# A change to a kernel

A Trainium2 kernel in raw Bass. Each change is traced through the code before it is run; then its result is given, and at the end why.

## The inputs

From the reference program:

~~~python
kernel_name = 'mk_xattn_ffn_d1_seqx_r4_1a51a3'
~~~

The reference program's inputs, by name, type and shape:

~~~text
x: float32 [4, 512, 512]
ctx_2048: float32 [4, 512, 512]
L0_xattn_Wh: float32 [4, 128, 128]
L0_xattn_wg_w: float32 [512, 512]
L0_xattn_wo_w: float32 [512, 512]
L0_xattn_gn_gamma: float32 [512]
L0_xattn_gn_beta: float32 [512]
L0_ffn_Wg: float32 [16, 512]
L0_ffn_W1: float32 [16, 352, 512]
L0_ffn_W3: float32 [16, 352, 512]
L0_ffn_W2: float32 [16, 512, 352]
L0_ffn_Ws1: float32 [704, 512]
L0_ffn_Ws3: float32 [704, 512]
L0_ffn_Ws2: float32 [512, 704]
~~~

## The kernel

This version passes the check below. Parts that the changes do not touch are left out, as marked.

~~~python
from contextlib import ExitStack
import concourse.bass as bass
from concourse import mybir
ALU = mybir.AluOpType
ACT = mybir.ActivationFunctionType
F32 = mybir.dt.float32
F32R = mybir.dt.float32r
BF16 = mybir.dt.bfloat16
I32 = mybir.dt.int32
U32 = mybir.dt.uint32
AX = mybir.AxisListType.X
P = 128
B, S, D = 4, 512, 512
H, HD = 4, 128
KT = D // P
ST = S // P
Q = 32
NQ = P // Q
TOK = B * S
NT = TOK // P
E, G, TOPG, TOPK = 16, 4, 2, 4
EG = E // G
INTER = 352
IC = 3
N_SHARED = 2
XR = 4
XG = 4
# ... lines 28 to 31 left out
WCOL = W13 + IC * D
NR = TOK * TOPK // P + E
# ... lines 34 to 48 left out
def pipeline(eng, tiles, parts, ramp=2, ring=2, each_pass=None):
    most = max(a for a, _ in parts)
    least = min(a for a, _ in parts)
    lo = min(max(0, ramp - least), tiles)
    hi = max(lo, tiles - max(0, most))
    hi -= (hi - lo) % ring
    def peeled(s):
        for ahead, fn in parts:
            t = s + ahead
            if 0 <= t < tiles:
                fn(t, t % ring, t // ring)
    for s in range(-max(0, most), lo):
        peeled(s)
    if hi > lo:
        with eng.Fori(0, (hi - lo) // ring) as j:
            if each_pass:
                each_pass(j)
            for u in range(ring):
                for ahead, fn in parts:
                    t = lo + u + ahead
# ... lines 69 to 85 stand in the diff
        while at < lo:
            peeled(at)
            at += 1
        if hi > lo:
            with eng.Fori(0, (hi - lo) // ring) as j:
# ... lines 91 to 100 stand in the diff
        at += 1
def xattn_moe(nc, x, heads, wg, wo, gn, wr, wexp, tables, qdecay, out):
    outer = ExitStack()
    with outer:
        def psum(name, shape, dt):
            return outer.enter_context(nc.psum_tensor(name, shape, dt))
        def sem(name):
            return outer.enter_context(nc.semaphore(name))
        def keep(name, shape, dt):
            return outer.enter_context(nc.sbuf_tensor(name, shape, dt))
# ... lines 111 to 115 left out
        with ExitStack() as parts:
            q_hi = parts.enter_context(nc.sbuf_tensor("q_hi", [P, B, S], F32R))
            q_lo = parts.enter_context(nc.sbuf_tensor("q_lo", [P, B, S], F32R))
            parts.enter_context(nc.sbuf_tensor("raw_keep", [P, WCOL - 2 * B * S + KT * D], F32))
# ... lines 120 to 127 left out
        with ExitStack() as early:
            def sb1(name, shape, dt):
                return early.enter_context(nc.sbuf_tensor(name, shape, dt))
# ... lines 131 to 143 left out
        with ExitStack() as routing:
            routing.enter_context(nc.sbuf_tensor("whi_first", [P, WCOL], F32))
            def sb4(name, shape, dt):
                return routing.enter_context(nc.sbuf_tensor(name, shape, dt))
# ... lines 148 to 157 left out
        with ExitStack() as late:
            late.enter_context(nc.sbuf_tensor("heads_keep", [P, KT * D + B * S + 2 * HCOL + AT_COL + HD + H * S + B + 2 * D], F32))
# ... lines 160 to 167 left out
        with ExitStack() as mid:
            def sb2(name, shape, dt):
                return mid.enter_context(nc.sbuf_tensor(name, shape, dt))
# ... lines 171 to 190 left out
        def sb3(name, shape, dt):
            return keep(name, shape, dt)
        xg = sb3("xg", [P, XG, D], F32)
        xhi = sb3("xhi", [P, 2, KT * P], F32R)
        xlo = sb3("xlo", [P, 2, KT * P], F32R)
        top8 = sb3("top8", [P, NT, 8], F32)
        top8f = sb3("top8f", [P, NT, 8], F32)
# ... lines 198 to 205 stand in the diff
        sloti = sb3("sloti", [P, NT * TOPK], I32)
        tabf = sb3("tabf", [1, NRP + E + 1 + NL], F32)
        order = sb3("order", [1, NRP + E + 1 + NL], I32)
        packf = sb3("packf", [1, NR // XG], F32)
        packed = sb3("packed", [1, NR // XG], I32)
# ... lines 211 to 216 stand in the diff
        ps = psum("ps", [P, 8, 512], F32)
        gate_d = nc.dram_tensor("gate_d", [TOK, D], F32, kind="Internal").ap()
# ... lines 219 to 224 stand in the diff
        x_loaded = [sem(f"x_loaded{r}") for r in range(XR)]
        cbf_ready, zero_ready, zeroed, y_zeroed = sem("cbf_ready"), sem("zero_ready"), sem("zeroed"), sem("y_zeroed")
        s1_stats, s1_aggr, s1_std, s1_rstd, s1_xn = (sem(f"s1_{n}") for n in ("stats", "aggr", "std", "rstd", "xn"))
        s1_tr = sem("s1_tr")
# ... lines 229 to 248 left out
        b_tr, b_xT, r_mm, r_ready = (sem(n) for n in ("b_tr", "b_xT", "r_mm", "r_ready"))
        xn_stored = [sem(f"xn_stored{r}") for r in range(XR)]
        rt, rt_low, rt_exp, rt_sel, rt_mm, rt_slots, rt_done = (sem(n) for n in ("rt", "rt_low", "rt_exp", "rt_sel", "rt_mm", "rt_slots", "rt_done"))
        raw_loaded = [sem(f"raw_loaded{p}") for p in range(2)]
        first_hi, first_lo, w_hi = (sem(n) for n in ("first_hi", "first_lo", "w_hi"))
        w13_ready, w2_ready = sem("w13_ready"), sem("w2_ready")
        xg_loaded = [sem(f"xg_loaded{r}") for r in range(XG)]
        x_tr = sem("x_tr")
# ... lines 257 to 262 stand in the diff
        scat_loaded = [sem(f"scat_loaded{r}") for r in range(XR)]
        scattered = [sem(f"scattered{r}") for r in range(XR)]
        gathered = [sem(f"gathered{r}") for r in range(GR)]
        comb = sem("comb")
# ... lines 267 to 272 left out
        def hold(eng, sem, value):
            if type(value) is not int:
                value = eng.snap(eng.to_reg(value))
            eng.wait_ge(c_loaded, 16)
            eng.wait_ge(sem, value)
# ... lines 278 to 280 left out
        def _(sp):
# ... lines 282 to 299 left out
            sp.dma_start(gn_sb[:, :, :], gn[None, :, :].to_broadcast([P, 2, D])).then_inc(w3_loaded, 16)
            sp.dma_start(wr_sb[:, :, :], wr.rearrange("(k p) n -> p k n", p=P)).then_inc(w3_loaded, 16)
            sp.wait_ge(zero_ready, 1)
            for c in range(NR // 8):
                sp.dma_start(xslot_d[c * 8 * P:(c + 1) * 8 * P, :].rearrange("(p r) n -> p r n", p=P),
                             zero[:, None, :].to_broadcast([P, 8, D])).then_inc(zeroed, 16)
            for c in range(NT * TOPK // 8, NR // 8):
                sp.dma_start(yslot_d[c * 8 * P:(c + 1) * 8 * P, :].rearrange("(p r) n -> p r n", p=P),
                             zero[:, None, :].to_broadcast([P, 8, D])).then_inc(y_zeroed, 16)
# ... lines 309 to 318 left out
            def store_xn(t, r, turn):
                sp.wait_ge(xn_ready, t + 1)
                sp.dma_start(rows(xn_d, t), xr[:, r, :]).then_inc(xn_stored[r], 16)
            def load_tile(base, src):
                def fn(t, r, turn):
                    sp.wait_ge(x_tr, base + t + 1)
                    blocks = rows(src, t).rearrange("(c i) (q n) -> i q c n", i=Q, q=NQ)
                    for q in range(NQ):
                        sp.dma_start(xg[q * Q:(q + 1) * Q, r, :].rearrange("i (c n) -> i c n", c=NQ),
                                     blocks[:, q, :, :]).then_inc(xg_loaded[r], 16)
                return fn
            def first_tiles(t, p, half):
                if 8 <= t < 8 + XG:
                    sp.wait_ge(gated, XG)
# ... lines 333 to 341 left out
            def store_y(t, r, turn):
                p = r % 2
                sp.wait_ge(y_out, 2 + NT + t + 1)
                sp.dma_start(rows(yslot_d, t), ysb[:, p, :]).then_inc(y_stored[p], 16)
            def store_out(t, r, turn):
                sp.wait_ge(y_out, 2 + NT + NR + t + 1)
                sp.wait_ge(comb, TOPK * (t + 1))
                sp.dma_start(rows(out, r * ST + turn), x1[:, t, :]).then_inc(out_stored[r % 2], 16)
            def load_scat(t, r, turn):
                if type(t) is not int or t >= XR:
                    sp.wait_ge(scattered[r], 16 * TOPK * turn)
                sp.dma_start(scat[:, r, :], rows(xn_d, t)).then_inc(scat_loaded[r], 16)
            pipeline(sp, NT, [(XG, next_tile), (3, load_scat)], ring=XG)
            sp.wait_ge(zeroed, 16 * (NR // 8))
            sp.wait_ge(rt_done, 1)
            def load_slots(t, r, turn):
                if type(t) is int and t < NL:
                    landed = sp.value_load(order[0:1, NRP + E + 1 + t:NRP + E + 2 + t], min_val=16 * TOPK, max_val=16 * TOPK * (NT // XR))
                    for i in range(XR):
                        hold(sp, scattered[i], landed)
                elif type(t) is int and t == NL:
# ... lines 363 to 371 stand in the diff
        def _(pool):
            def load_head(h):
                pool.wait_ge(s_mm, ST * (h - 1))
# ... lines 375 to 391 left out
            def at_remainder(h, j):
                blk = slice(AT_OFF[j], AT_OFF[j] + S - P * j)
                pool.wait_ge(at_high, ST * h + j + 1)
                pool.tensor_tensor(at_lo[:, blk], at_sb[:, blk], at_hi[:, blk].bitcast(F32), ALU.subtract).then_inc(at_rest, 1)
            def ctx_remainder(h):
                for b in range(B):
                    cols = slice(b * S, (b + 1) * S)
                    pool.wait_ge(c_high, B * h + b + 1)
                    pool.tensor_tensor(ctx_lo[:, cols], head_in[:, h % 2, cols], ctx_hi[:, cols].bitcast(F32), ALU.subtract).then_inc(c_rest, 1)
            def q_remainder(h):
                for b in range(B):
                    pool.wait_ge(q_high, B * h + b + 1)
                    pool.tensor_tensor(q_lo[:, b, :], q_sb[:, b, :], q_hi[:, b, :].bitcast(F32), ALU.subtract).then_inc(q_rest, 1)
            def first_gates():
# ... lines 406 to 408 left out
                pool.tensor_tensor(gate_gamma, gin[:, 0, :], gn_sb[:, 0, :], ALU.mult).then_inc(gate_affine, 1)
                pool.tensor_tensor(gate_beta, gin[:, 0, :], gn_sb[:, 1, :], ALU.mult).then_inc(gate_affine, 1)
                pool.sem_inc(o_gamma, 1)
                pool.sem_inc(o_beta, 1)
            def wo_remainder(h):
                pool.wait_ge(wo_high, h + 1)
                pool.tensor_tensor(wo_lo[:, h, :], wo_sb[:, h, :], wo_hi[:, h, :].bitcast(F32), ALU.subtract).then_inc(wo_low, 1)
# ... lines 416 to 432 left out
            pool.dma_start(raw[:, 0, :], wexp[0, :, :]).then_inc(raw_loaded[0], 16)
            def split(o, p, half, before):
                up, down = slice(0, W13), slice(W13, WCOL)
                hold(pool, raw_loaded[p], 16 * (half + 1))
                hold(pool, mm1, 2 + before)
                pool.tensor_copy(whi[:, p, up], raw[:, p, up]).then_inc(w_hi, 1)
                hold(pool, w_hi, 2 * o - 3)
                pool.tensor_tensor(wlo[:, p, up], raw[:, p, up], whi[:, p, up].bitcast(F32), ALU.subtract).then_inc(w13_ready, 1)
                hold(pool, mm2, before)
                pool.tensor_copy(whi[:, p, down], raw[:, p, down]).then_inc(w_hi, 1)
                hold(pool, w_hi, 2 * o - 2)
                pool.tensor_tensor(wlo[:, p, down], raw[:, p, down], whi[:, p, down].bitcast(F32), ALU.subtract).then_inc(w2_ready, 1)
            def next_raw(o, p):
                hold(pool, w13_ready, o + 1)
                hold(pool, w2_ready, o + 1)
                pool.dma_start(raw[:, p, :], wexp[bass.ds(o + 2, 1), :, :].rearrange("a p n -> p (a n)")).then_inc(raw_loaded[p], 16)
            def affine(t, p, half):
                hold(pool, o_normed, t + 1)
                pool.tensor_tensor(o_sb[:, bass.ds(t, 1), :], o_sb[:, bass.ds(t, 1), :], gn_sb[:, 0:1, :], ALU.mult).then_inc(o_gamma, 1)
                hold(pool, o_gamma, t + 1)
                pool.tensor_tensor(o_sb[:, bass.ds(t, 1), :], o_sb[:, bass.ds(t, 1), :], gn_sb[:, 1:2, :], ALU.add).then_inc(o_beta, 1)
            def first_low(t):
                pool.wait_ge(first_hi, t + 1)
                at = slice(t * PIECE, (t + 1) * PIECE)
                pool.tensor_tensor(wlo[:, 0, at], raw[:, 0, at], whi[:, 0, at].bitcast(F32), ALU.subtract).then_inc(first_lo, 1)
                if t == W13 // PIECE:
                    pool.wait_ge(first_lo, t + 1)
                    pool.sem_inc(w13_ready, 1)
            for t in range(1, NT):
                if t == B:
                    pool.wait_ge(wo_low, KT)
                    pool.wait_ge(o_mm, ST * H)
                    pool.dma_start(raw[:, 1, :], wexp[1, :, :]).then_inc(raw_loaded[1], 16)
# ... lines 466 to 470 left out
            pool.wait_ge(first_lo, NT)
            pool.sem_inc(w2_ready, 1)
            pool.wait_ge(gated, NT)
# ... lines 474 to 479 stand in the diff
            pool.wait_ge(zeroed, 16 * (NR // 8))
            for t in range(NT):
                if t == XR:
                    pool.wait_ge(rt_slots, 2)
                pool.wait_ge(mm1, 2 + (min(t + 2, NT) if t else 1))
# ... lines 485 to 493 left out
            pool.wait_ge(rt_done, 1)
            def tiles_through(o):
                return pool.value_load(order[0:1, bass.ds(o + NRP - 2, 1)], min_val=NT, max_val=NT + NR)
            def set_and_next(o, p, half):
                split(o + 2, p, half + 1, tiles_through(o + 2))
                if type(o) is int and o == 0:
                    pool.wait_ge(first_lo, 2 * NT)
                    pool.dma_start(raw[:, 1, :], wexp[3, :, :]).then_inc(raw_loaded[1], 16)
# ... lines 502 to 509 left out
            for t in range(NT):
                if 1 <= t < GR:
                    pool.wait_ge(gathered[t - 1], 16 * TOPK)
                if t >= GR:
                    pool.wait_ge(mm1, 2 + NT + NR + t - 2)
                    pool.wait_ge(comb, TOPK * (t - GR + 1))
# ... lines 516 to 520 left out
        def _(act):
            act.sem_inc(s1_gate, 2)
            act.sem_inc(y_out, 2)
# ... lines 524 to 526 left out
            def wg_split(ks):
                for k in ks:
                    act.wait_ge(w1_loaded[k], 16)
                    act.activation(wg_hi[:, k, :], wg_sb[:, k, :], ACT.Copy).then_inc(wg_high, 1)
# ... lines 531 to 538 left out
            def evac_1(t, p, half):
                act.wait_ge(s1_tr, XR + t + 1)
                act.wait_ge(s1_mm, t + 1)
                act.activation(xn_hi[:, p, :, :], ps[:, p, :], ACT.Copy).then_inc(s1_xT, 1)
# ... lines 543 to 571 left out
            def head(h, p, half):
# ... lines 573 to 578 left out
                for j in range(ST):
# ... lines 580 to 583 left out
                    if j == 1:
                        act.wait_ge(sum_mm, h + 1)
                        act.wait_ge(o_ready, ST * h)
                        act.activation(v_sum, ps[:, 6, :], ACT.Copy).then_inc(sum_ready, 1)
# ... lines 588 to 623 left out
            def first_high(slot):
                def fn(t, p, half):
                    if slot and type(t) is int and t == 0:
                        act.wait_ge(raw_loaded[1], 16)
                    act.activation(whi[:, slot, bass.ds(t * PIECE, PIECE)], raw[:, slot, bass.ds(t * PIECE, PIECE)], ACT.Copy).then_inc(first_hi, 1)
                return fn
            def evac_a(t, p, half):
# ... lines 631 to 633 left out
                act.activation(xT[:, p, :, :], ps[:, p, :], ACT.Copy).then_inc(a_xT, 1)
            std_o(0)
            act.sem_inc(o_normed, 1)
# ... lines 637 to 644 left out
            def evac_b(t, p, half):
                act.wait_ge(b_tr, t + 1)
                if type(t) is not int or t >= 2:
                    act.wait_ge(r_mm, t - 1)
                act.activation(xT2[:, p, :, :], ps[:, 4 + p, :], ACT.Copy).then_inc(b_xT, 1)
            def std_3(t, p, half):
                act.wait_ge(l_aggr, t + 1)
# ... lines 652 to 657 stand in the diff
                return fn
            def x_high(base):
                def fn(t, p, half):
                    act.wait_ge(x_tr, XG + base + t + 1)
                    act.wait_ge(mm1, base + t + 1)
                    act.activation(xhi[:, p, :], ps[:, p, :], ACT.Copy).then_inc(x_hi, 1)
                return fn
            def keep_tile(t, p):
                act.wait_ge(r_mm, t + 1)
                act.activation(logits[:, bass.ds(t, 1), :], ps[:, 6 + p:7 + p, 0:E], ACT.Copy).then_inc(r_ready, 1)
# ... lines 668 to 676 left out
            pipeline(act, NT, [(1, evac_on), (4, norm_ahead), (0, std_late), (0, std_3), (-2, evac_b_on), (0, first_high(0)), (-3, keep_logits), (0, early)])
            act.activation(sg[:, 0:1], const[:, C_EPS:C_EPS + 1], ACT.Silu).then_inc(warm, 1)
# ... lines 679 to 681 left out
            x_high(0)(1, 1, 0)
            keep_tile(NT - 2, 0)
            keep_tile(NT - 1, 1)
            act.wait_ge(warm, 2)
# ... lines 686 to 697 stand in the diff
            def x_high_on(t, p, half):
                if type(t) is not int or t >= 2:
                    x_high(0)(t, p, half)
            def silu_on(t, p, half):
                if type(t) is not int or t >= 1:
                    silu_g(0)(t, p, half)
            def second_high(t, p, half):
# ... lines 705 to 707 left out
                    if 0 <= i < NT:
                        first_high(1)(i, p, half)
            def exponents(t, p, half):
                if type(t) is int and t == 5:
# ... lines 712 to 720 stand in the diff
            pe.sem_inc(s1_mm, 2)
            pe.sem_inc(mm1, 2)
            pe.wait_ge(zero_ready, 1)
            for i in range(3):
                pe.matmul(ps[:, 7, :], zero[:, 0:P], zero[:, :], start=True, stop=True)
            pe.wait_ge(c_loaded, 16)
            def transposes(dst, src, n, done):
                for k in range(n):
                    mm = pe.transpose(dst[:, k * P:(k + 1) * P], src[:, k * P:(k + 1) * P], ident)
                mm.then_inc(done, 1)
# ... lines 731 to 870 left out
            def router(t, r, turn):
# ... lines 872 to 875 left out
                elif t == 0:
                    pe.wait_ge(o_ready, ST * H)
                for k in range(KT):
                    mm = pe.matmul(ps[:, 6 + p, 0:E], xT2[:, p, k, :], wr_sb[:, k, :], start=(k == 0), stop=(k == KT - 1))
                mm.then_inc(r_mm, 1)
# ... lines 881 to 897 stand in the diff
                            c = (2 * k + m) * INTER
                            xh, xl = xhi[:, p, k * P:(k + 1) * P], xlo[:, p, k * P:(k + 1) * P]
                            wh, wl = whi[:, a, c:c + INTER], wlo[:, a, c:c + INTER]
                            pe.matmul(ps[:, 2 + m, 0:INTER], xh, wh, start=(k == 0), stop=False)
                            pe.matmul(ps[:, 2 + m, 0:INTER], xh, wl, start=False, stop=False)
                            mm = pe.matmul(ps[:, 2 + m, 0:INTER], xl, wh, start=False, stop=(k == KT - 1))
                    if 1 in halves:
                        mm.then_inc(mm1, 1)
                return fn
            def first(t, place):
# ... lines 908 to 930 left out
            def down(base, which):
                def fn(t, r, turn):
                    p = r % 2
# ... lines 934 to 947 stand in the diff
                        mm = pe.matmul(ps[:, 5 + p, :], hl, wh, start=False, stop=(k == IC - 1))
                    mm.then_inc(mm2, 1)
                return fn
            def tr_h(base):
                def fn(t, p, half):
                    if base == 0 and type(t) is int and t == 0:
# ... lines 954 to 960 stand in the diff
                words[:] = [pe.value_load(packed[0:1, bass.ds(j + i, 1)], min_val=0, max_val=32 ** XG - 1) for i in range(2)]
            def routed(t, entry):
                if type(t) is int:
                    need = pe.value_load(order[0:1, t:t + 1], min_val=2, max_val=E + 1)
                else:
                    need = words[entry // XG] // 32 ** (entry % XG) % 32
                return bass.ds((need + 1) % 2, 1), need
            def last(t, place):
                return 1, NW
            def up_on(t, r, turn):
                if type(t) is int and t == 1:
                    up(0, first, (1,))(t, r, turn)
# ... lines 973 to 983 stand in the diff
                p = r % 2
                hold(dve, x_loaded[r], 16 * (turn + 1))
                dve.bn_stats(st1[:, p, :], xq[:, r, :]).then_inc(s1_stats, 1)
                hold(dve, s1_stats, t + 1)
                dve.bn_aggr(mv1[:, p, :], st1[:, p, :]).then_inc(s1_aggr, 1)
            def norm_1(t, r, turn):
# ... lines 990 to 993 left out
                dve.tensor_scalar(xq[:, r, :], xq[:, r, :], mv1[:, p, 0:1], sd1[:, p, 1:2], ALU.subtract, ALU.mult).then_inc(s1_xn, 1)
            def low_1(t, r, turn):
# ... lines 996 to 999 left out
                dve.tensor_tensor(xn_lo[:, p, :, :], ps[:, p, :].rearrange("p (k n) -> p k n", k=KT),
                                  xn_hi[:, p, :, :].bitcast(F32), ALU.subtract).then_inc(s1_xlo, 1)
            def wg_rest(k):
                dve.wait_ge(wg_high, k + 1)
                dve.tensor_tensor(wg_lo[:, k, :], wg_sb[:, k, :], wg_hi[:, k, :].bitcast(F32), ALU.subtract).then_inc(wg_low, 1)
# ... lines 1005 to 1021 left out
            dve.sem_inc(x_tr, XG)
# ... lines 1023 to 1027 left out
            def queries(h):
                dve.wait_ge(s_mm, ST * h)
                for b in range(B):
                    dve.wait_ge(q_mm, B * h + b + 1)
                    dve.tensor_tensor(q_sb[:, b:b + 1, :], ps[:, q_bank(h, b):q_bank(h, b) + 1, :], qdec[:, h:h + 1, :], ALU.mult).then_inc(q_ready, 1)
# ... lines 1033 to 1036 left out
            def scores(h):
                for j in range(ST):
                    dve.wait_ge(s_abs, ST * h + j + 1)
                    blk = at_sb[:, AT_OFF[j]:AT_OFF[j] + S - P * j]
                    dve.tensor_scalar(blk, blk, 1.0, 0.0, ALU.subtract, ALU.max).then_inc(at_max, 1)
# ... lines 1042 to 1105 left out
            last = H - 1
# ... lines 1107 to 1131 left out
            def second_low(t):
                dve.wait_ge(first_hi, NT + t + 1)
                at = slice(t * PIECE, (t + 1) * PIECE)
                dve.tensor_tensor(wlo[:, 1, at], raw[:, 1, at], whi[:, 1, at].bitcast(F32), ALU.subtract).then_inc(first_lo, 1)
# ... lines 1136 to 1144 left out
            def norm_x2(t, r, turn):
# ... lines 1146 to 1149 left out
                if type(t) is not int or t >= 2:
                    dve.wait_ge(b_tr, t - 1)
                if type(t) is not int or t >= XR:
                    dve.wait_ge(xn_stored[r], 16 * turn)
                dve.tensor_scalar(xr[:, r:r + 1, :], x1[:, bass.ds(t, 1), :], mv1[:, p, 0:1], sd1[:, p, 1:2],
                                  ALU.subtract, ALU.mult).then_inc(xn_ready, 1)
# ... lines 1156 to 1160 left out
            def h_mult(base):
                def fn(t, p, half):
                    dve.wait_ge(silu, base + t + 1)
                    dve.wait_ge(h_tr, base + t)
                    dve.tensor_tensor(hx[:, 0:INTER], ps[:, 3, 0:INTER], sg[:, :], ALU.mult).then_inc(h_ready, 1)
                return fn
            def x_turn(base):
                def fn(t, r, turn):
                    p = r % 2
                    dve.wait_ge(xg_loaded[r], 16 * NQ * (base // XG + turn + 1))
                    if base or type(t) is not int or t >= 2:
                        dve.wait_ge(x_lo, base + t - 1)
                    dve.transpose(ps[:, p, :], xg[:, r, :].rearrange("p (c k j) -> p k c j", c=NQ, k=KT)).then_inc(x_tr, 1)
                return fn
            def x_low(base):
                def fn(t, r, turn):
                    p = r % 2
                    dve.wait_ge(x_hi, base + t + 1)
# ... lines 1179 to 1188 stand in the diff
                dve.wait_ge(mm2, base + t + 1)
                dve.tensor_tensor(x1[:, bass.ds(t, 1), :], x1[:, bass.ds(t, 1), :], ps[:, 5 + p:6 + p, :], ALU.add).then_inc(y_out, 1)
              return fn
            mine = gsc[:, :, :, None].to_broadcast([P, NT, G, G])
# ... lines 1193 to 1210 left out
            def r_groups(q):
# ... lines 1212 to 1214 left out
                for t in range(PART * q, PART * (q + 1)):
                    last = dve.max(top8[:, t, :], masked[:, t, :])
                step(last)
            def r_indices(q):
                for t in range(PART * q, PART * (q + 1)):
                    last = dve.max_index(top8i[:, t, :], top8[:, t, :], masked[:, t, :])
# ... lines 1221 to 1249 left out
            def r_shifted():
                first = top8[:, :, 0:1]
                step(dve.tensor_tensor(score[:, :, :], logits[:, :, :], first.to_broadcast([P, NT, E]), ALU.subtract))
                dve.tensor_tensor(top8f[:, :, 0:TOPK], top8[:, :, 0:TOPK], first.to_broadcast([P, NT, TOPK]), ALU.subtract).then_inc(rt_low, 1)
# ... lines 1254 to 1272 left out
            def r_packed():
# ... lines 1274 to 1279 left out
                dve.tensor_copy(packed[:, :], packf[:, :]).then_inc(rt_done, 1)
# ... lines 1281 to 1296 left out
                    r_shifted()
                if t == 6:
                    r_weights()
            def x_turn_r(t, r, turn):
# ... lines 1301 to 1313 stand in the diff
                        second_low(i)
                if type(t) is int and t == NT - 3:
                    dve.wait_ge(first_lo, 2 * NT)
                    dve.sem_inc(w13_ready, 1)
                    dve.sem_inc(w2_ready, 1)
            def x_turn_on(t, r, turn):
                if type(t) is not int or t >= XG:
                    x_turn(0)(t, r, turn)
# ... lines 1322 to 1330 left out
            def between(t, r, turn):
# ... lines 1332 to 1342 left out
                if s == 16:
                    x_turn(0)(1, 1, 0)
                    r_experts(0)
                    x_low(0)(1, 1, 0)
            pipeline(dve, NT, [(2, gate_ahead), (1, low_on), (0, stats_late), (0, norm_x1), (-1, norm_x2), (-3, between)], ramp=NT, ring=XR)
            r_beaten(1)
            r_groups(1)
            dve.wait_ge(h_pad, 1)
            h_mult(0)(0, 0, 0)
            r_indices(1)
# ... lines 1353 to 1366 stand in the diff
                    for n in range(begin, end):
                        t, k = n // TOPK, n % TOPK
                        if k == 0:
                            dve.wait_ge(gathered[t % GR], 16 * TOPK * (t // GR + 1))
                        dve.wait_ge(y_out, issued["y_out"])
                        if n:
                            dve.wait_ge(comb, n)
                        dve.scalar_tensor_tensor(x1[:, t:t + 1, :], gath[:, t % GR, k:k + 1, :], top8[:, t:t + 1, k],
                                                 x1[:, t:t + 1, :], ALU.mult, ALU.add).then_inc(comb, 1)
                        issued["comb"] += 1
# ... lines 1377 to 1385 stand in the diff
    r = np.arange(P)
    c[:, C_ID:C_ID + P] = np.eye(P)
    c[:, C_UP:C_UP + P] = r[:, None] < r[None, :]
    c[:, C_ONE:C_ONE + P] = 1.0
    e = np.arange(E)
    c[:, C_IOTA:C_IOTA + E] = e
    c[:, C_CAP:C_CAP + E] = P * e
    c[:, C_LT:C_LT + E * E] = (e[None, :] < e[:, None]).reshape(-1)
# ... lines 1394 to 1401 left out
    c[:, C_KDEC:C_KDEC + H * ST] = key.reshape(H * ST, P).T
    return c, query.astype(np.float32)
def kernel(**inputs):
    import numpy as np
    import concourse.bacc as bacc
    from concourse.bass_utils import run_bass_kernel_spmd as run
    x = np.ascontiguousarray(inputs["x"]).reshape(TOK, D)
    ctxT = np.ascontiguousarray(inputs["ctx_2048"]).reshape(TOK, D).T.reshape(H, HD, TOK)
# ... lines 1410 to 1428 stand in the diff
              "tables_in": tables, "qdecay_in": qdecay}
    arrays = {n: np.ascontiguousarray(a) for n, a in arrays.items()}
    nc = bacc.Bacc("TRN2", target_bir_lowering=False, num_devices=1)
    aps = [nc.dram_tensor(n, a.shape, mybir.dt.from_np(a.dtype), kind="ExternalInput").ap() for n, a in arrays.items()]
    out = nc.dram_tensor("y_out", (B, S, D), F32, kind="ExternalOutput").ap()
    xattn_moe(nc, *aps, out.rearrange("b s d -> (b s) d"))
    r = run(nc, [arrays], core_ids=[0])
    return r.results[0]["y_out"]
~~~

## The check

Each version is built for the chip and then run in the instruction-level simulator with its race detector on. The run must end, and the outputs must be finite and agree with the reference within bounds. A version can fail by a data race, a semaphore race, a deadlock, NaN or inf, wrong values, a read of memory that it has not written, or a refusal by the build. The simulator fills memory that was never written with NaN and refuses most reads of bytes that still belong to an earlier tile.

## Change 1, to the kernel above

~~~diff
--- before.py
+++ after.py
@@ -69,17 +69,19 @@
                     fn(ring * j + t, t % ring, j + t // ring)
     for s in range(hi, tiles - min(0, least)):
         peeled(s)
-def stream(eng, phases, aheads, ring, ramp=2):
+def stream(eng, phases, ring, ramp=2):
+    aheads = [a for ph in phases for a, fn in ph[2]]
     most, least = max(aheads), min(aheads)
     starts = [sum(ph[0] for ph in phases[:i]) for i in range(len(phases) + 1)]
     def peeled(s):
-        for i, ahead in enumerate(aheads):
-            for p, (tiles, looped, fns, each_pass) in enumerate(phases):
+        for i in range(len(phases[0][2])):
+            for p, (tiles, looped, parts, each_pass) in enumerate(phases):
+                ahead, fn = parts[i]
                 t = s + ahead - starts[p]
-                if 0 <= t < tiles and fns[i]:
-                    fns[i](t, t % ring, t // ring)
+                if 0 <= t < tiles and fn:
+                    fn(t, t % ring, t // ring)
     at = -max(0, most)
-    for p, (tiles, looped, fns, each_pass) in enumerate(phases):
+    for p, (tiles, looped, parts, each_pass) in enumerate(phases):
         lo = starts[p] + min(max(0, ramp - least), tiles)
         hi = max(lo, starts[p] + tiles - max(0, most))
         hi = hi - (hi - lo) % ring if looped else lo
@@ -91,10 +93,10 @@
                 if each_pass:
                     each_pass(j)
                 for u in range(ring):
-                    for i, ahead in enumerate(aheads):
+                    for ahead, fn in parts:
                         t = lo - starts[p] + u + ahead
-                        if fns[i]:
-                            fns[i](ring * j + t, t % ring, j + t // ring)
+                        if fn:
+                            fn(ring * j + t, t % ring, j + t // ring)
             at = hi
     while at < starts[-1] - min(0, least):
         peeled(at)
@@ -198,8 +200,8 @@
         score = sb3("score", [P, NT, E], F32)
         total = sb3("total", [P, 2, NT], F32)
         hx = sb3("hx", [P, IC * P], F32)
-        hhi = sb3("hhi", [P, IC * P], F32R)
-        hlo = sb3("hlo", [P, IC * P], F32R)
+        hhi = [sb3("hhi", [P, IC * P], F32R)]
+        hlo = [sb3("hlo", [P, IC * P], F32R)]
         sg = sb3("sg", [P, INTER], F32)
         ntile = sb3("ntile", [P, 2, E], F32)
         slotf = sb3("slotf", [P, NT * TOPK], F32)
@@ -211,6 +213,10 @@
         ecmp = sb3("ecmp", [1, NR, E], F32)
         ysb = sb3("ysb", [P, 2, D], F32)
         scat = sb3("scat", [P, XR, D], F32)
+        hhi.append(sb3("hhi_odd", [P, IC * P], F32R))
+        hlo.append(sb3("hlo_odd", [P, IC * P], F32R))
+        hrow = sb3("hrow", [P, 2, IC * P], F32)
+        hblk = sb3("hblk", [P, XG, IC * P], F32)
         wo_sb = raw[:, 1, 0:KT * D].rearrange("p (k n) -> p k n", k=KT)
         gate_gamma, gate_beta = head_in[:, 0, 2 * S:3 * S], head_in[:, 0, 3 * S:4 * S]
         gath = raw[:, :, :].rearrange("p a n -> p (a n)")[:, 0:GR * TOPK * D].rearrange("p (r k n) -> p r k n", r=GR, k=TOPK)
@@ -219,6 +225,7 @@
         xn_d = nc.dram_tensor("xn_d", [TOK, D], F32, kind="Internal").ap()
         xslot_d = nc.dram_tensor("xslot_d", [NR * P, D], F32, kind="Internal").ap()
         yslot_d = nc.dram_tensor("yslot_d", [NR * P, D], F32, kind="Internal").ap()
+        h_d = nc.dram_tensor("h_d", [XG * P, IC * P], F32, kind="Internal").ap()
         qdec_loaded = sem("qdec_loaded")
         c_loaded, t_loaded, w3_loaded = sem("c_loaded"), sem("t_loaded"), sem("w3_loaded")
         w1_loaded = [sem(f"w1_loaded{c}") for c in range(KT)]
@@ -257,6 +264,8 @@
         x_hi, x_lo = sem("x_hi"), sem("x_lo")
         mm1 = sem("mm1")
         silu, h_ready, h_tr, h_hi, h_lo, h_pad = (sem(n) for n in ("silu", "h_ready", "h_tr", "h_hi", "h_lo", "h_pad"))
+        h_stored = [sem(f"h_stored{r}") for r in range(XG)]
+        h_loaded = [sem(f"h_loaded{r}") for r in range(XG)]
         mm2 = sem("mm2")
         y_out = sem("y_out")
         y_stored = [sem(f"y_stored{p}") for p in range(2)]
@@ -363,9 +372,26 @@
                     for i in range(XR):
                         sp.wait_ge(scattered[i], 16 * TOPK * (NT // XR))
                 load_tile(NT, xslot_d)(t, r, turn)
+            def store_h(t, r, turn):
+                if type(t) is int and t == NR - 1:
+                    return
+                hold(sp, h_ready, NT + t + 1)
+                if type(t) is not int or t >= XG:
+                    hold(sp, h_loaded[r], 16 * NQ * turn)
+                sp.dma_start(h_d[r * P:(r + 1) * P, :], hrow[:, r % 2, :]).then_inc(h_stored[r], 16)
+            def load_h(t, r, turn):
+                if type(t) is int and t == NR - 1:
+                    return
+                hold(sp, h_stored[r], 16 * (turn + 1))
+                if type(t) is not int or t >= XG:
+                    hold(sp, h_tr, NT + t - XG + 1)
+                blocks = h_d[r * P:(r + 1) * P, :].rearrange("(c i) (q n) -> i q c n", i=Q, q=NQ)
+                for q in range(NQ):
+                    sp.dma_start(hblk[q * Q:(q + 1) * Q, r, :].rearrange("i (c n) -> i c n", c=NQ),
+                                 blocks[:, q, :, :]).then_inc(h_loaded[r], 16)
             sp.wait_ge(y_zeroed, 16 * (NR - NT * TOPK) // 8)
-            stream(sp, [(NR, True, (load_slots, store_y, None), None),
-                        (NT, False, (load_tile(NT + NR, xn_d), None, store_out), None)], (XG, -1, -3), XG)
+            stream(sp, [(NR, True, [(0, store_h), (XG + 2, load_slots), (-3, store_y), (0, load_h)], None),
+                        (NT, False, [(0, None), (XG + 2, load_tile(NT + NR, xn_d)), (-4, store_out), (0, None)], None)], XG)
             for p in range(2):
                 sp.wait_ge(out_stored[p], 16 * (NT // 2))
         @block.gpsimd
@@ -474,6 +500,9 @@
             pool.memset(hx[:, :], 0.0).then_inc(h_pad, 1)
             for r in range(XR):
                 pool.wait_ge(xn_stored[r], 16 * (NT // XR))
+            pool.wait_ge(b_tr, NT)
+            pool.wait_ge(r_mm, NT)
+            pool.memset(hrow[:, :, :], 0.0).then_inc(h_pad, 1)
             pool.wait_ge(first_lo, NT)
             pool.dma_start(raw[:, 0, :], wexp[2, :, :]).then_inc(raw_loaded[0], 16)
             pool.wait_ge(rt_slots, 1)
@@ -652,6 +681,10 @@
                 act.activation(sd1[:, p, 0:1], mv1[:, p, 1:2], ACT.Sqrt, bias=const[:, C_EPS:C_EPS + 1]).then_inc(l_std, 1)
             def silu_g(base):
                 def fn(t, p, half):
+                    if base == NT and type(t) is int and t == NR - 1:
+                        act.wait_ge(silu, base + t)
+                        act.sem_inc(silu, 1)
+                        return
                     act.wait_ge(mm1, 2 + base + t + 1)
                     act.wait_ge(h_ready, base + t)
                     act.activation(sg[:, :], ps[:, 2, 0:INTER], ACT.Silu).then_inc(silu, 1)
@@ -686,12 +719,22 @@
             silu_g(0)(0, 0, 0)
             def h_high(base):
                 def fn(t, p, half):
+                    if base == NT and type(t) is int and t == NR - 1:
+                        return
                     act.wait_ge(h_tr, base + t + 1)
-                    act.wait_ge(mm2, base + t)
-                    act.activation(hhi[:, :], ps[:, 4, 0:IC * P], ACT.Copy).then_inc(h_hi, 1)
+                    if base or type(t) is not int or t >= 2:
+                        act.wait_ge(mm2, base + t - 1)
+                    act.activation(hhi[p][:, :], ps[:, 4, 0:IC * P], ACT.Copy).then_inc(h_hi, 1)
+                    if base == NT and type(t) is int and t == NR - 2:
+                        act.wait_ge(h_hi, base + t + 1)
+                        act.sem_inc(h_hi, 1)
                 return fn
             def y_evac(t, p, half):
                 act.wait_ge(mm2, NT + t + 1)
+                if type(t) is int and t == NR - 1:
+                    act.wait_ge(y_out, 2 + NT + t)
+                    act.sem_inc(y_out, 1)
+                    return
                 if type(t) is not int or t >= 2:
                     act.wait_ge(y_stored[p], 16 * half)
                 act.activation(ysb[:, p, :], ps[:, 5 + p, :], ACT.Copy).then_inc(y_out, 1)
@@ -712,9 +755,15 @@
                     act.wait_ge(rt_low, 1)
                     act.activation(score[:, :, :], score[:, :, :], ACT.Exp).then_inc(rt_exp, 1)
                     act.activation(top8f[:, :, 0:TOPK], top8f[:, :, 0:TOPK], ACT.Exp).then_inc(rt_exp, 1)
-            pipeline(act, NT, [(1, x_high_on), (0, silu_on), (0, h_high(0)), (0, second_high), (0, exponents)], ramp=12)
-            stream(act, [(NR, True, (x_high(NT), silu_g(NT), y_evac, h_high(NT)), None),
-                         (NT, True, (x_high(NT + NR), silu_g(NT + NR), None, h_high(NT + NR)), None)], (1, 0, -1, 0), 2)
+            def expert_high(t, p, half):
+                if type(t) is int and t >= NT - 2:
+                    x_high(NT)(t - NT + 2, p, 0)
+            def x_high_e(t, p, half):
+                if type(t) is not int or t >= 2:
+                    x_high(NT)(t, p, half)
+            pipeline(act, NT, [(1, x_high_on), (0, silu_on), (0, h_high(0)), (0, second_high), (0, exponents), (0, expert_high)], ramp=12)
+            stream(act, [(NR, True, [(0, silu_g(NT)), (-2, h_high(NT)), (2, x_high_e), (-3, y_evac)], None),
+                         (NT, True, [(0, silu_g(NT + NR)), (-1, h_high(NT + NR)), (2, x_high(NT + NR)), (0, None)], None)], 2)
         @block.tensor
         def _(pe):
             pe.sem_inc(s1_tr, XR)
@@ -881,17 +930,21 @@
             def up(base, which, halves=(0, 1)):
                 def fn(t, r, turn):
                     p = r % 2
-                    a, need = which(t, 2 + r)
+                    a, need = which(t, XG + (r + 2) % XG)
+                    two = base == NT and type(t) is int and t in (2, 3)
                     pe.wait_ge(x_lo, base + t + 1)
-                    if 1 in halves:
+                    if 1 in halves and not two:
                         pe.wait_ge(h_ready, base + t)
                     else:
                         pe.wait_ge(silu, base + t)
                     if base == NT and type(t) is int and t == NR - 1:
+                        pe.wait_ge(mm1, 2 + base + t)
                         pe.sem_inc(mm1, 1)
                         return
                     pe.wait_ge(w13_ready, need)
                     for m in halves:
+                        if two and m:
+                            pe.wait_ge(h_ready, base + t)
                         if base == 0 and type(t) is int and t == 0:
                             pe.wait_ge(x1_ready, NT - 1 + m)
                         for k in range(KT):
@@ -934,14 +987,14 @@
                     a, need = which(t, (r + 2) % XG)
                     pe.wait_ge(h_lo, base + t + 1)
                     if base == NT and type(t) is int and t == NR - 1:
-                        pe.wait_ge(y_out, base + t + 1)
+                        pe.wait_ge(mm2, base + t)
                         pe.sem_inc(mm2, 1)
                         return
                     pe.wait_ge(w2_ready, need)
                     pe.wait_ge(y_out, base + t + 1)
                     for k in range(IC):
                         c = W13 + k * D
-                        hh, hl = hhi[:, k * P:(k + 1) * P], hlo[:, k * P:(k + 1) * P]
+                        hh, hl = hhi[p][:, k * P:(k + 1) * P], hlo[p][:, k * P:(k + 1) * P]
                         wh, wl = whi[:, a, c:c + D], wlo[:, a, c:c + D]
                         pe.matmul(ps[:, 5 + p, :], hh, wh, start=(k == 0), stop=False)
                         pe.matmul(ps[:, 5 + p, :], hh, wl, start=False, stop=False)
@@ -954,7 +1007,7 @@
                         pe.wait_ge(h_pad, 1)
                     pe.wait_ge(h_ready, base + t + 1)
                     pe.wait_ge(h_lo, base + t)
-                    transposes(ps[:, 4, :], hx[:, :], IC, h_tr)
+                    transposes(ps[:, 4, :], hrow[:, p % 2, :] if base else hx[:, :], IC, h_tr)
                 return fn
             words = []
             def load_words(j):
@@ -973,11 +1026,18 @@
                     route()
                 elif type(t) is not int or t:
                     up(0, first)(t, r, turn)
+            def down_on(t, r, turn):
+                if type(t) is int and t == NT - 1:
+                    pe.wait_ge(rt_done, 1)
+                    up(NT, routed)(0, 0, 0)
+                down(0, first)(t, r, turn)
+            def up_e(t, r, turn):
+                if type(t) is not int or t:
+                    up(NT, routed)(t, r, turn)
             up(0, first, (0,))(1, 1, 0)
-            pipeline(pe, NT, [(-1, down(0, first)), (0, tr_h(0)), (1, up_on)], ring=XG, ramp=3)
-            pe.wait_ge(rt_done, 1)
-            stream(pe, [(NR, True, (down(NT, routed), tr_h(NT), up(NT, routed)), load_words),
-                        (NT, True, (down(NT + NR, last), tr_h(NT + NR), up(NT + NR, last)), None)], (-1, 0, 1), XG)
+            pipeline(pe, NT, [(-1, down_on), (0, tr_h(0)), (1, up_on)], ring=XG, ramp=3)
+            stream(pe, [(NR, True, [(0, None), (-2, down(NT, routed)), (2, up_e)], load_words),
+                        (NT, True, [(0, tr_h(NT + NR)), (-1, down(NT + NR, last)), (2, up(NT + NR, last))], None)], XG)
         @block.vector
         def _(dve):
             def stats_1(t, r, turn):
@@ -1179,10 +1239,41 @@
                     dve.tensor_tensor(xlo[:, p, :], ps[:, p, :], xhi[:, p, :].bitcast(F32), ALU.subtract).then_inc(x_lo, 1)
                 return fn
             def h_low(base):
-                def fn(t, p, half):
+                def fn(t, r, turn):
+                    p = r % 2
+                    if base == NT and type(t) is int and t == NR - 1:
+                        return
                     dve.wait_ge(h_hi, base + t + 1)
-                    dve.tensor_tensor(hlo[:, :], ps[:, 4, 0:IC * P], hhi[:, :].bitcast(F32), ALU.subtract).then_inc(h_lo, 1)
+                    dve.tensor_tensor(hlo[p][:, :], ps[:, 4, 0:IC * P], hhi[p][:, :].bitcast(F32), ALU.subtract).then_inc(h_lo, 1)
+                    if base == NT and type(t) is int and t == NR - 2:
+                        dve.wait_ge(h_lo, base + t + 1)
+                        dve.sem_inc(h_tr, 1)
+                        dve.sem_inc(h_lo, 1)
                 return fn
+            def h_row(base):
+                def fn(t, r, turn):
+                    if base == NT and type(t) is int and t == NR - 1:
+                        dve.wait_ge(h_ready, base + t)
+                        dve.sem_inc(h_ready, 1)
+                        return
+                    dve.wait_ge(silu, base + t + 1)
+                    if base == NT:
+                        if type(t) is int and t == 0:
+                            dve.wait_ge(h_pad, 2)
+                        if type(t) is not int or t >= 2:
+                            dve.wait_ge(h_stored[(r + 2) % XG], 16 * (turn + r // 2))
+                    elif t < 2:
+                        dve.wait_ge(h_stored[2 - t], 16 * (NR // XG))
+                    else:
+                        dve.wait_ge(h_tr, base + t - 1)
+                    dve.tensor_tensor(hrow[:, r % 2, 0:INTER], ps[:, 3, 0:INTER], sg[:, :], ALU.mult).then_inc(h_ready, 1)
+                return fn
+            def h_turn(t, r, turn):
+                if type(t) is int and t == NR - 1:
+                    return
+                dve.wait_ge(h_loaded[r], 16 * NQ * (turn + 1))
+                dve.wait_ge(h_lo, NT + t)
+                dve.transpose(ps[:, 4, 0:IC * P], hblk[:, r, :].rearrange("p (c k j) -> p k c j", c=NQ, k=IC)).then_inc(h_tr, 1)
             def add_shared(base):
               def fn(t, r, turn):
                 p = r % 2
@@ -1301,13 +1392,12 @@
                 if type(t) is not int or t >= 2:
                     x_turn(NT)(t, r, turn)
             def x_low_r(t, r, turn):
-                if type(t) is not int or t >= 1:
+                if type(t) is not int or t >= 2:
                     x_low(NT)(t, r, turn)
             def expert_rows(t, r, turn):
-                if type(t) is int and t == NT - 1:
-                    x_turn(NT)(0, 0, 0)
-                    x_low(NT)(0, 0, 0)
-                    x_turn(NT)(1, 1, 0)
+                if type(t) is int and t >= NT - 2:
+                    x_turn(NT)(t - NT + 2, r - 2, 0)
+                    x_low(NT)(t - NT + 2, r - 2, 0)
             def second_set(t, r, turn):
                 for i in (2 * t - 8, 2 * t - 7) if type(t) is int else ():
                     if 0 <= i < NT:
@@ -1353,14 +1443,14 @@
             r_experts(1)
             h_low(0)(0, 0, 0)
             x_turn(0)(2, 2, 0)
-            issued = {"comb": 0, "y_out": 2 + NT + NR}
+            issued = {"comb": 0, "y_out": 2 + NT}
             def add_last(t, r, turn):
                 p = r % 2
                 dve.wait_ge(mm2, NT + NR + t + 1)
                 if issued["comb"]:
                     dve.wait_ge(comb, issued["comb"])
                 dve.tensor_tensor(x1[:, t:t + 1, :], x1[:, t:t + 1, :], ps[:, 5 + p:6 + p, :], ALU.add).then_inc(y_out, 1)
-                issued["y_out"] += 1
+                issued["y_out"] = 2 + NT + NR + t + 1
             def combine(quarter):
                 def fn(s, r, turn):
                     begin, end = (max(0, min(TOPK * NT, ((4 * u + v) - 4 * LAG) * PACE // 8)) for u, v in ((s, quarter), (s, quarter + 1)))
@@ -1377,9 +1467,10 @@
                 return fn
             pipeline(dve, NT, [(2, x_turn_on), (1, x_low_on), (0, h_mult_on), (0, route_1), (0, route_2), (-1, add_shared(0)), (0, h_low_on),
                                (0, second_set), (0, expert_rows)], ramp=11, ring=XG)
-            stream(dve, [(NR, True, (x_turn_r, None, x_low_r, None, h_mult(NT), None, None, h_low(NT), None), None),
-                         (NT, False, (x_turn(NT + NR), combine(0), x_low(NT + NR), combine(1), h_mult(NT + NR), add_last, combine(2),
-                                      h_low(NT + NR), combine(3)), None)], (2, 0, 1, 0, 0, -1, 0, 0, 0), XG)
+            stream(dve, [(NR, True, [(0, h_row(NT)), (-2, h_turn), (0, None), (2, x_turn_r), (-2, h_low(NT)), (0, None), (2, x_low_r),
+                                     (0, None), (0, None), (0, None)], None),
+                         (NT, False, [(0, h_row(NT + NR)), (0, None), (0, combine(0)), (2, x_turn(NT + NR)), (-1, h_low(NT + NR)), (0, combine(1)),
+                                      (2, x_low(NT + NR)), (-2, add_last), (0, combine(2)), (0, combine(3))], None)], XG)
 def constants():
     import numpy as np
     c = np.zeros((P, C_ALL), np.float32)
@@ -1410,19 +1501,21 @@
     wh = np.ascontiguousarray(inputs["L0_xattn_Wh"])
     heads = np.concatenate([ctxT, wh, wh.transpose(0, 2, 1)], axis=2)
     gn = np.stack([inputs["L0_xattn_gn_gamma"], inputs["L0_xattn_gn_beta"]])
-    def pieces(w1, w3, w2):
+    def pieces(w1, w3, w2, turned):
         def blocked(w):
             return w.T.reshape(NQ, KT, Q, INTER).transpose(1, 0, 2, 3).reshape(KT, P, INTER)
         up = np.stack([blocked(w1), blocked(w3)], axis=2)
         down = np.zeros((IC * P, D), w2.dtype)
         down[:INTER] = w2.T
+        if turned:
+            down = down.reshape(NQ, IC, Q, D).transpose(1, 0, 2, 3).reshape(IC * P, D)
         return np.concatenate([up.transpose(1, 0, 2, 3).reshape(P, W13),
                                down.reshape(IC, P, D).transpose(1, 0, 2).reshape(P, IC * D)], axis=1)
     w1, w3, w2 = (np.asarray(inputs[f"L0_ffn_W{n}"]) for n in (1, 3, 2))
     s1, s3, s2 = (np.asarray(inputs[f"L0_ffn_Ws{n}"]) for n in (1, 3, 2))
-    shared = [pieces(s1[i * INTER:(i + 1) * INTER], s3[i * INTER:(i + 1) * INTER], s2[:, i * INTER:(i + 1) * INTER])
+    shared = [pieces(s1[i * INTER:(i + 1) * INTER], s3[i * INTER:(i + 1) * INTER], s2[:, i * INTER:(i + 1) * INTER], False)
               for i in range(N_SHARED)]
-    wexp = np.stack([shared[0]] + [pieces(w1[e], w3[e], w2[e]) for e in range(E)] + [shared[1]])
+    wexp = np.stack([shared[0]] + [pieces(w1[e], w3[e], w2[e], True) for e in range(E)] + [shared[1]])
     tables, qdecay = constants()
     arrays = {"x_in": x, "heads_in": heads, "wg_in": inputs["L0_xattn_wg_w"], "wo_in": inputs["L0_xattn_wo_w"],
               "gn_in": gn, "router_in": np.asarray(inputs["L0_ffn_Wg"]).T, "wexp_in": wexp,
~~~

### Trace

1. Hunks in order.
 - `stream`: aheads move inside each phase's parts.
 - `hhi`, `hlo` become lists of two. New `hrow` (2 slots), `hblk` (4 slots), DRAM `h_d`, semaphores `h_stored[4]`, `h_loaded[4]`.
 - SP: `store_h`, `load_h`, loads 6 ahead, `store_y` at -3, `store_out` at -4.
 - Pool: memset of `hrow`, `h_pad` to 2.
 - ACT: skips for tile NR-1 in `silu_g`, `h_high`, `y_evac`; new order silu 0, h_high -2/-1, x_high +2, y_evac -3.
 - PE: `up` two ahead with `two`, `down` at -2/-1, expert `tr_h` gone, `down_on` starts expert tile 0.
 - DVE: `h_row`, `h_turn`, `h_low` with a slot, `expert_rows` for two tiles, `issued["y_out"]` from 2 + NT.
 - Host: expert down weights permuted when `turned`.

2. Sizes: NT = 16; NR = 2048·4/128 + 16 = 80. At most 64 + 15 = 79 expert tiles hold rows, so skipping tile 79 loses nothing.

3. Is the transposed h matched to the weights? `hblk[q*32+i, c*96+n]` is h[c·32+i, q·96+n]. After the 32×32 transposes over (k, c), partition q·32+j of piece k holds h column q·96+k·32+j. The host puts down row q·96+k·32+j at k·128+q·32+j. They agree, and only experts get True. Columns 352 to 383 of `hrow` are zero from the memset, waited for by `dve.wait_ge(h_pad, 2)`. The values hold.

4. Packed words on PE: aheads 2 and -2 give lo = 4, hi = 76. In pass j, `up` takes t = 4j+6..4j+9 with entries 4..7, that is word j+1; `down` takes t = 4j+2..4j+5 with entries 0..3, word j. Word w covers 4w+2..4w+5 both times, as in the old numbering (old `up` at t = 4, entry 2). The largest word is 18 of 20.

5. Can a slot of the h round trip be overwritten early? `h_row(t)` waits `h_stored[(r+2)%4] >= 16*(turn + r//2)`: t=2 waits slot 0 for 16, t=4 slot 2 for 16, which is tile t-2's store. `store_h(4)` waits `h_loaded[0] >= 64`. `load_h(4)` waits h_tr 17, which is `h_turn(0)`. At the shared tail, t=0 waits `h_stored[2] >= 320`, the twentieth store (tile 78), and t=1 waits slot 1, twentieth store (tile 77). Each wait on `h_stored` or `h_loaded` is for the full DMA count, which the Trainium skill's DMA page asks for. Closed.

6. PSUM bank 4: `h_turn` waits `h_lo` NT + t, so `h_high` and `h_low` of the previous tile are done. `h_high` into slot p waits mm2 for tile t-2. After tile 78, `h_low` waits h_lo 95 and then raises h_tr and h_lo to 96; PE's `tr_h(96)(0)` waits h_lo 96. Banks 2 and 3: `two` at t = 2, 3 waits silu before bank 2 and h_ready before bank 3. No conflict.

7. Deadlock at the hand-over? DVE trip 14 runs `x_turn(NT)(0)`, which may need every scatter. Pool's last scatters wait mm1 18, that is shared `up(15)` on PE trip 14, needing x_lo 16 and h_ready 15; both precede `expert_rows` in DVE trip 14. ACT's `x_high(NT)(0)` needs mm1 17, which is `up(14)`. In a middle trip s: `h_row(s)` needs silu(s), which needs up(s) from PE trip s-2; `h_turn(s-2)` needs SP trip s-2, whose `load_slots(s+4)` needs only `x_turn(s)` from DVE trip s-2. No cycle in the printed lines.

8. Bytes of the new tensors: growth is 12,288 bytes per partition. The total cannot be formed from what is printed. Pool waits `b_tr` and `r_mm` at NT before touching `hrow`; ACT has waited r_mm NT in `keep_tile` before it writes `hhi_odd`; `hlo_odd` and `hblk` follow through h_hi and h_ready.

9. Next, counts raised by more than one engine. `y_out`: ACT raises 2, DVE's `add_shared` 16, ACT's `y_evac` 80, DVE's `add_last` 16. At the first change, `y_evac(0)` needs mm2 17, from `down` after `h_low(NT)(0)`, which DVE runs after `add_shared(15)`. VectorE is strict FIFO by the Trainium skill's TensorE page, so that change is ordered.

10. Second change, ACT tile 79 to DVE `add_last(0)`. In ACT trip 82 the order is silu(2), `h_high(96)(1)`, `x_high(96)(4)`, `y_evac(79)`. The last waits mm2 96 and y_out 97, then `act.sem_inc(y_out, 1)`. In DVE trip 82, `add_last(0)` comes after `x_low(96)(4)` and waits mm2 97, plus comb if any was issued. Does mm2 97 imply ACT's increment? It comes from `down(96)(0)`, PE trip 81, which waits h_lo 97 and y_out 96+0+1 = 97. Count 97 is 2+16+79, `y_evac(78)`. h_lo 97 rests on `h_high(96)(0)`, ACT trip 81, before `y_evac(79)`.

11. In the old order `y_evac(79)` ran in ACT trip 80 just ahead of `h_high(96)(0)`, so h_hi carried the order. The new aheads (-3 against -1) drop that. Could DVE's `x_low(4)` carry it? It waits for `x_high(4)`, which still precedes `y_evac(79)`. PE's tile-79 `down` no longer waits y_out either; it raises mm2 alone.

12. Could comb order it? Gathers presumably depend on the last stores, but LAG is left out. A combine in DVE trip 80 or 81 would hold up ACT trip 82; if the first combine stands after `add_last(0)`, `issued["comb"]` is 0 at `add_last(0)` and no comb wait exists.

13. Who waits at the ambiguous count? SP's `store_y(79)` waits 2+16+79+1 = 98, and PE's `down(96)(1)` waits 96+1+1 = 98. From 97, either ACT's `sem_inc` or DVE's `add_last(0)` can make 98. Data is harmless: `ysb[1]` was filled by tile 77, and bank 6 was read by then. At 99 both increments are in. The fault is in the semaphore alone.

14. Other counts: h_ready, h_lo and silu each have one incrementing engine here; mm1 and mm2 are PE's; h_tr passes from PE to DVE and back through h_lo. These close.

15. Forecast: data ordering, values and progress hold on the printed lines. The increments of `y_out` by ACT's skipped tile 79 and by DVE's first `add_last` are unordered, with two waits at 98 that either can meet. A semaphore race is the likely first report; a comb wait in the omitted lines is the main way it could be closed.

Verdict before the run: it fails with a semaphore race (chance of passing: 35 in 100).

### Result

The version failed with a semaphore race.

~~~text
SemaphoreRace: DVE (I-8814) increments semaphore 229:y_out from 98 to 99 and is not ordered after PE (I-7015)'s wait for it >= 98, which can be met by Activation (I-3261) (incremented it to 98) and also by this update: on hardware the wait may pass after either.
~~~

## Trying a fix

Steps 10 to 13 found it: DVE (I-8814) is `add_last(0)`, Activation (I-3261) is the `sem_inc` of `y_evac(79)`, and PE (I-7015) is `down(96)(1)` waiting for `y_out` at 98. DVE must therefore wait for 98 before its first increment.

~~~diff
--- before.py
+++ after.py
@@ -1448,4 +1448,6 @@
                 p = r % 2
                 dve.wait_ge(mm2, NT + NR + t + 1)
+                if t == 0:
+                    dve.wait_ge(y_out, 2 + NT + NR)
                 if issued["comb"]:
                     dve.wait_ge(comb, issued["comb"])
~~~

With the wait, DVE's step from 98 to 99 follows every increment that a wait for 98 counts, in PE and in SP's `store_y(79)`. ACT reaches its `sem_inc` after `x_high(96)(4)`, on `mm2` 96 and its own 97, neither of which needs `add_last(0)`, so no cycle forms. Later `add_last` tiles follow in DVE's order. The remaining risk is a fault that the first report hid, in the left-out gather or combine lines. Chance of passing: 82 in 100.

The patched version passed the check.

The run confirms that this wait closes the reported race and that no other fault follows in the check; the patched version was not run on a chip. The patch cures the fault for the check. It gives up only the freedom of `add_last(0)` to run before ACT's increment for tile 79. Raising the `y_out` wait of `down(96)(0)` to 98 would, by the printed lines, order it too, but would hold PE earlier; that was not run.

## Why change 1 failed

The rule behind the message: an update that could meet a wait in place of a counted increment has to be ordered after that wait, or after the increments that the wait counted. The added wait supplies the second.

In the kernel before the change, `y_evac` at ahead -1 stood before `h_high` on ACT, so h_hi, h_lo and mm2 carried the order to DVE's first `add_last`.

By the code a chip's data is not harmed: bank 6 was read by `y_evac(77)`, count 96, before PE's earlier wait for 97, and tile 79 moves no live data.

On a chip. Only the checker objects to this; by the code and the pages no harm to the result on a chip follows (not run).

The trace in hindsight. The trace's forecast was right. Steps 9 to 11 and 13 decided it, and they hold.

Step 12 rested on `LAG`, which is left out, and on a presumption about gathers; the message settles that no comb wait ordered the increment. Step 13's second waiter, `store_y(79)`, is not named in the message; the added wait covers it too. The patched version's pass is consistent with steps 3 to 8 finding no second fault, including the space total that step 8 could not form.

To carry over. When pipeline offsets move and two engines increment one semaphore in turn, check at each change of engine that the next engine's first increment is still ordered, directly or through another semaphore, after the previous engine's last one, including a bare `sem_inc` of a skipped tile, or else after every wait that it could meet in that one's place.
